# A change to a kernel

A Trainium2 kernel in raw Bass. Each change is traced through the code before it is run; then its result is given, and at the end why.

## The inputs

From the reference program:

~~~python
kernel_name = 'mk_perceiver_d1_seqx_r2_3bd1bc'
~~~

The reference program's inputs, by name, type and shape:

~~~text
x: float32 [4, 128, 512]
ctx_1024: float32 [4, 2048, 512]
mask_1x1xSxS2_ik0: int32 [1, 1, 128, 2048]
L0_xattn_Wq: float32 [512, 512]
L0_xattn_bq: float32 [512]
L0_xattn_Wk: float32 [512, 512]
L0_xattn_bk: float32 [512]
L0_xattn_Wv: float32 [512, 512]
L0_xattn_bv: float32 [512]
L0_xattn_Wo: float32 [512, 512]
L0_xattn_bo: float32 [512]
L0_attn_Wq: float32 [512, 512]
L0_attn_Wk: float32 [512, 512]
L0_attn_Wv: float32 [512, 512]
L0_attn_Wo: float32 [512, 512]
L0_attn_gamma: float32 [512]
L0_attn_beta: float32 [512]
L0_ffn_qweights: int32 [6, 512, 512]
L0_ffn_scales: float32 [6, 512, 32]
L0_ffn_biases: float32 [6, 512]
L0_ffn_lora_a: float32 [6, 32, 512]
L0_ffn_lora_b: float32 [6, 512, 32]
L0_ffn_ln_gamma: float32 [3, 512]
L0_ffn_ln_beta: float32 [3, 512]
~~~

## The kernel

This version passes the check below. Parts that the changes do not touch are left out, as marked.

~~~python
from contextlib import ExitStack
import math
import numpy as np
import concourse.bass as bass
from concourse import mybir
ALU = mybir.AluOpType
ACT = mybir.ActivationFunctionType
AX = mybir.AxisListType
F32 = mybir.dt.float32
F32R = mybir.dt.float32r
F16 = mybir.dt.float16
BF16 = mybir.dt.bfloat16
I32 = mybir.dt.int32
P = 128
B = 4
D = 512
KD = D // P
H = 16
HD = D // H
S2 = 2048
NKC = S2 // 512
NI = 2 * B
HI = H // 2
KEY_STACK = (0, 1, 0)
QUERY_STACK = (0, 0, 1)
KROWS = 3 * HD
KSLOTS = 4
VW = 3 * HD + 2
LOW, HIGH, MID = (slice(HD * n, HD * n + HD) for n in range(3))
SCALE = HD ** -0.5
NEG = -1.0e30
LN_EPS = 1e-5
PSHIFT = math.log(4096.0)
NG = HI * NKC
NT = NI * NG
NPAIR = NI * HI * 2
LEAD = 6
LAG = 2
AHEAD = 3
PTR = 4
TB = 2
TILES = (("k", 0, 0), ("v", 0, 0), ("v", 1, 0), ("k", 0, 1), ("v", 0, 1), ("k", 1, 0), ("v", 1, 1), ("k", 1, 1),
         ("v", 0, 2), ("v", 1, 2), ("k", 0, 2), ("k", 1, 2), ("k", 0, 3), ("k", 1, 3), ("v", 0, 3), ("v", 1, 3))
NTILE = len(TILES)
KTILE = {(t, c): n for n, (kind, t, c) in enumerate(TILES) if kind == "k"}
VRANK = {n: sum(kind == "v" for kind, _, _ in TILES[:n]) for n in range(NTILE)}
NV = 8
FIRST_USE = [min(n for n in range(NTILE) if TILES[n][2] == c) for c in range(NKC)]
LAST_USE = [max(n for n in range(NTILE) if TILES[n][2] == c) for c in range(NKC)]
NBLK = 3
NU = B * H // 4
DEQ = 1.0 / 7.5
WXO, WQ, WK, WV, WAO = range(5)
SLOT = [0, 1, 2, 3, 0]
NF = 2 * NBLK
FSLOT = [1, 2, 3, 0, 1, 2]
FFREE = [8, 12, 16, 20, 24, 28]
NW = NF * KD
WSTEP = [4 + 7 * j if j < NW // 2 else 107 + 7 * (j - NW // 2) for j in range(NW)]
LSTEP = [j - 28 for j in range(NW)]
RGUESS = float(0x5F3759DF - (1 << 22) - (1 << 30))
def wait(eng, sem, value):
    if not (isinstance(value, int) and value <= 0):
        eng.wait_ge(sem, value)
def tile_step(m):
    return 2 * m + 1 - AHEAD - NG
def pieces_by(step):
    return max(0, min(KD * NTILE * NI, 2 * (step + AHEAD + NG + 1)))
def chunk_step(g):
    if g < 2:
        return None
    return tile_step(NTILE * ((g - 2) // NKC) + LAST_USE[(g - 2) % NKC]) + 1
def v_rank(m):
    return NV * (m // NTILE) + VRANK[m % NTILE]
class Steps:
    def __init__(self, eng, sem, base):
        self.eng, self.sem, self.base, self.n = eng, sem, base, 0
    def mark(self, ins):
        self.n += 1
        ins.then_inc(self.sem, 1)
        return self.base + self.n
    def need(self, value):
        self.eng.wait_ge(self.sem, value)
def build(nc, x, ctxT, mask, wqT, wkT, wvT, woT, bq, bk, bv, bo,
          aqT, akT, avT, aoT, a_gamma, a_beta, fqT, fsT, f_bias, f_la, f_lbT, f_gamma, f_beta, out):
    ctx = ExitStack()
    with ctx:
        def sb(name, shape, dt, st=ctx):
            return st.enter_context(nc.sbuf_tensor(name, shape, dt))
        def sem(name):
            return ctx.enter_context(nc.semaphore(name))
        ps = ctx.enter_context(nc.psum_tensor("ps", [P, 8, 512], F32))
# ... lines 93 to 96 left out
        o_tok = sb("o_tok", [P, B, D], F32)
# ... lines 98 to 104 left out
        stats = sb("stats", [P, B, 6], F32)
        mv = sb("mv", [P, B, 2], F32)
        rs = sb("rs", [P, B], F32)
        rt = sb("rt", [P, B], F32)
        nh = sb("nh", [P, B], F32)
# ... lines 110 to 156 left out
        def f_w(j):
            return x_sb[:, j % 2]
        f_scale, f_rank = x_sb[:, 2], x_sb[:, 3]
        xn0 = sm[:, 0, :].rearrange("p (b d) -> p b d", b=B)
        mraw = sm[:, 1, :].bitcast(I32)
        wraw1 = x_sb[:].rearrange("p b d -> p (b d)").rearrange("p (a k o) -> p a k o", a=2, k=KD)
        st1.close()
        l_dram = nc.dram_tensor("lora_scratch", (NW, P, D), F32, kind="Internal").ap()
        w_dram = nc.dram_tensor("w_scratch", (NF, 2, D, D), F32, kind="Internal").ap()
        q_dram = nc.dram_tensor("q_scratch", (2, D, B * P), F32, kind="Internal").ap()
# ... lines 167 to 171 left out
        aTlo = sb("aTlo", [P, KD, D], F32R, st2)
        tok = sb("tok", [P, B, D], F32, st2)
        g32 = sb("g32", [P, KD, D], F32, st2)
        st0 = ExitStack()
# ... lines 176 to 183 left out
        vh2 = sb("vh2", [P, B, H, VW], BF16, st3)
        vrest2 = tok
        sm2 = sb("sm2", [P, 2, 4, P], F32, st3)
        pthi2 = sb("pthi2", [P, 2, 4, P], F16, st3)
# ... lines 188 to 196 left out
        s_xn = sem("xn_ready")
        s_t0 = sem("xn_transposed")
        s_t0h = sem("xnT_hi_ready")
        s_t0l = sem("xnT_lo_ready")
        s_wq_hi, s_wq_lo = sem("wq_hi_ready"), sem("wq_lo_ready")
        s_q = sem("q_mm_done")
        s_qh, s_ql = sem("q_hi_ready"), sem("q_lo_ready")
        s_w = [sem("k_weights_loaded"), sem("v_weights_loaded")]
        s_x2, s_bo = sem("x_loaded_again"), sem("out_bias_loaded")
        q_out = sem("q_stored")
        s_w_hi, s_w_lo = sem("kv_weights_hi"), sem("kv_weights_lo")
        s_c = [[sem("ctx_loaded%d_%d" % (n, k)) for k in range(KD)] for n in range(2)]
        s_c_hi, s_c_lo = [sem("ctx_hi_even"), sem("ctx_hi_odd")], sem("ctx_lo")
        kv_mm = sem("kv_mm_done")
        kv_hi = sem("kv_hi_ready")
        kv_lo = sem("kv_lo_ready")
        v_mid = sem("v_mid_ready")
        v_low = sem("v_low_ready")
        q_stack = [sem("q_stack_loaded0"), sem("q_stack_loaded1")]
        k_stack = [[sem("k_stack_loaded%d_%d" % (n, half)) for half in range(2)] for n in range(KSLOTS)]
        scores = sem("scores_done")
        masked = sem("scores_masked")
        nbias = sem("neg_max_ready")
        exps = sem("exp_done")
        tps = sem("weights_transposed")
        pt_hi, pt_lo = sem("weights_hi_ready"), sem("weights_lo_ready")
        pv = sem("pv_done")
        o_ready = sem("attn_out_ready")
        s_raw = [sem("raw_loaded0"), sem("raw_loaded1")]
        s_Whi, s_Wlo = sem("W_hi_ready"), sem("W_lo_ready")
        s_lin = sem("linear_done")
        s_T = sem("act_transposed")
        s_g = sem("act_full_ready")
        s_ah, s_al = sem("act_hi_ready"), sem("act_lo_ready")
        s_res = sem("residual_ready")
        s_tok = sem("tokens_ready")
        s_xb = sem("residual_bias_added")
        s_k2 = sem("self_k_ready")
        s_q2 = sem("self_q_ready")
        s_v1, s_vr, s_v2, s_v3 = sem("self_v_hi"), sem("self_v_rest"), sem("self_v_mid"), sem("self_v_low")
        u_s, u_m, u_nb, u_e = sem("self_scores"), sem("self_masked"), sem("self_neg_max"), sem("self_exp")
        u_t, u_h, u_l, u_pv, u_o = (sem("self_transposed"), sem("self_w_hi"), sem("self_w_lo"),
                                    sem("self_pv"), sem("self_out"))
        u_sum = sem("self_out_summed")
        s_pre = sem("vector_steps")
        s_ones2, s_h = sem("self_v_ones"), sem("h_ready")
        w_in = [sem("ffn_chunk_loaded0"), sem("ffn_chunk_loaded1")]
        w_out = [sem("ffn_chunk_stored0"), sem("ffn_chunk_stored1")]
        w_lora, w_lh, w_ls = sem("lora_loaded"), sem("lora_hi"), sem("lora_stacked")
        l_mm, l_ev = sem("lora_product"), sem("lora_product_copied")
        l_out = [sem("lora_product_stored%d" % n) for n in range(4)]
        s_vo = sem("odd_v_ones")
        w_dq, w_sc, w_ad = sem("ffn_levels"), sem("ffn_scaled"), sem("lora_added")
        w_hi, w_lo = sem("ffn_hi"), sem("ffn_lo")
        s_fw = [sem("ffn_weight_loaded%d" % n) for n in range(4)]
        s_fb, s_fbz, s_fbh, s_fbs = sem("bias_loaded"), sem("bias_rows_zero"), sem("bias_hi"), sem("bias_stacked")
        s_tab = sem("gelu_table_input")
        s_hb = sem("x_added")
        s_out, s_fin = sem("out_stored"), sem("out_ready")
        block = ctx.enter_context(nc.Block())
        ctxT_v = ctxT.rearrange("(k p) t -> p k t", p=P)
        def wview(w):
            return w.rearrange("(k p) o -> p k o", p=P)
        @block.sync
        def _(sp):
            sp.dma_start(x_sb[:], x.rearrange("(b p) d -> p b d", p=P)).then_inc(s_x, 16)
            sp.dma_start(craw[:, 1], wview(wqT)).then_inc(s_wq, 16)
            sp.dma_start(b_q[:], bq).then_inc(s_cst, 16)
            def load_kv_weights(p, into):
                for a, w in enumerate((wkT, wvT)):
                    sp.dma_start(into[:, a], wview(w)[:, :, 256 * p:256 * p + 256]).then_inc(s_w[a], 16)
            def ctx_load(g):
                i, c = g // NKC, g % NKC
                if g >= 2:
                    last = NTILE * ((g - 2) // NKC) + LAST_USE[(g - 2) % NKC]
                    sp.wait_ge(kv_mm, last + 1)
                for k in range(KD):
                    sp.dma_start(craw[:, g % 2, k], ctxT_v[:, k, (i % 4) * S2 + 512 * c:(i % 4) * S2 + 512 * c + 512]
                                 ).then_inc(s_c[g % 2][k], 16)
            ctx_load(0)
            load_kv_weights(0, wraw)
            sp.dma_start(b_k[:, :, 0:2], bk.rearrange("p (a m) -> p a m", a=2)).then_inc(s_cst, 16)
            sp.dma_start(b_v[:], bv).then_inc(s_cst, 16)
            sp.dma_start(g_a[:], a_gamma).then_inc(s_cst, 16)
            sp.dma_start(be_a[:], a_beta).then_inc(s_cst, 16)
            sp.dma_start(g_f[:], f_gamma).then_inc(s_cst, 16)
            sp.dma_start(be_f[:], f_beta).then_inc(s_cst, 16)
            sp.dma_start(mraw, mask).then_inc(s_m, 16)
            for t, src in enumerate((f_la, f_lbT)):
                for quad in range(4):
                    sp.dma_start(lora_raw[32 * quad:32 * quad + 32, t], src.rearrange("f r d -> r f d")).then_inc(w_lora, 16)
# ... lines 288 to 295 left out
            def stack_queries(q):
                wait(sp, scores, 8 * (q - 1))
                i = q // 2
                b, at = i % 4, 256 * (i // 4) + 128 * (q % 2)
                for quad, part in enumerate(QUERY_STACK):
                    sp.dma_start(qst[HD * quad:HD * quad + HD, q % 2].bitcast(F32),
                                 q_dram[part, at:at + 128, P * b:P * b + P].rearrange("(h f) t -> f h t", f=HD)
                                 ).then_inc(q_stack[q % 2], 16)
            def stack_keys(i, h, half):
                sp.wait_ge(kv_lo, NTILE * i + KTILE[h // 4, 2 * half + 1] + 1)
                wait(sp, scores, 2 * HI * i + 2 * (h - KSLOTS) + half + 1)
                j, s = h % 4, slice(1024 * half, 1024 * half + 1024)
                for quad, part in enumerate(KEY_STACK):
                    sp.dma_start(kst[HD * quad:HD * quad + HD, j, s].bitcast(F32),
                                 kparts[HD * j:HD * j + HD, part, h // 4, s].bitcast(F32)
                                 ).then_inc(k_stack[j][half], 16)
            def load_raw(n):
                if n >= 2:
                    sp.wait_ge(s_Wlo, n - 1)
                sp.dma_start(raw[:, n % 2], wview((woT, aqT, akT, avT, aoT)[n])).then_inc(s_raw[n % 2], 16)
            def lora_store(j):
                sp.wait_ge(l_ev, j + 1)
                sp.dma_start(l_dram[j], x_sb[:, j % 4]).then_inc(l_out[j % 4], 16)
            def ffn_chunk_load(j):
                if j == 0:
                    for n in range(4):
                        sp.wait_ge(l_out[n], 16 * (NW // 4))
                if j == NW // 2:
                    sp.wait_ge(s_w_lo, 4)
                wait(sp, w_out[j % 2], 32 * (j // 2))
                wait(sp, w_ad, j)
                f, rows = j // KD, slice(P * (j % KD), P * (j % KD) + P)
                sp.dma_start(f_w(j).bitcast(I32), fqT[f, rows]).then_inc(w_in[j % 2], 16)
                sp.dma_start(f_scale, fsT[f, rows]).then_inc(w_in[j % 2], 16)
                sp.dma_start(f_rank, l_dram[j]).then_inc(w_in[j % 2], 16)
            def ffn_chunk_store(j):
                f, rows = j // KD, slice(P * (j % KD), P * (j % KD) + P)
                sp.wait_ge(w_lo, j + 1)
                sp.dma_start(w_dram[f, 0, rows], f_hi[:, j % 2].bitcast(F32)).then_inc(w_out[j % 2], 16)
                sp.dma_start(w_dram[f, 1, rows], f_w(j)).then_inc(w_out[j % 2], 16)
# ... lines 336 to 386 left out
        def _(pool):
# ... lines 388 to 391 left out
            nc.gpsimd.memset(is_low[:], 0.0).then_inc(s_tab, 1)
            pool.wait_ge(s_tab, 2)
            nc.gpsimd.affine_select(out=is_low[:, 2:3], in_=is_low[:, 2:3], compare_op=ALU.not_equal, fill=-1.0, base=-1,
                                    pattern=[[0, 1]], channel_multiplier=1).then_inc(s_tab, 1)
            for n, (quad, t) in enumerate(((1, 0), (3, 0), (2, 1), (3, 1))):
                pool.wait_ge(s_tab, n + 3)
                nc.gpsimd.memset(is_low[32 * quad:32 * quad + 32, t:t + 1], -1.0).then_inc(s_tab, 1)
            pool.wait_ge(s_tab, 7)
            nc.gpsimd.memset(vh[0][:, :, :, 3 * HD:VW], 1.0).then_inc(s_id, 1)
            pool.wait_ge(s_id, 4)
            nc.gpsimd.affine_select(out=ident[:], in_=ident[:], compare_op=ALU.not_equal, fill=1.0, base=0,
                                    pattern=[[-1, P]], channel_multiplier=1).then_inc(s_id, 1)
            nc.gpsimd.affine_select(out=causal[:], in_=causal[:], compare_op=ALU.is_ge, fill=NEG, base=0,
                                    pattern=[[-1, P]], channel_multiplier=1).then_inc(s_id, 1)
            nc.gpsimd.affine_select(out=rowmask[:], in_=rowmask[:], compare_op=ALU.is_ge, fill=0.0, base=0,
                                    pattern=[[-HD, 4]], channel_multiplier=1).then_inc(s_id, 1)
            pool.wait_ge(s_id, 7)
            nc.gpsimd.affine_select(out=rowmask[:], in_=rowmask[:], compare_op=ALU.is_ge, fill=0.0, base=HD - 1,
                                    pattern=[[HD, 4]], channel_multiplier=-1).then_inc(s_id, 1)
            pool.wait_ge(s_wq_hi, 1)
            pool.wait_ge(s_wq_hi, 1)
            nc.gpsimd.tensor_tensor(clo[:, 1], craw[:, 1], chi[:, 1].bitcast(F32), ALU.subtract).then_inc(s_wq_lo, 1)
            def kv_weights_lo(p, a, source):
                pool.wait_ge(s_w_hi, 2 * p + a + 1)
                nc.gpsimd.tensor_tensor(wlo[:, a], source[:, a], whi[:, a].bitcast(F32), ALU.subtract).then_inc(s_w_lo, 1)
            def ctx_lo(g):
                for k in range(KD):
                    pool.wait_ge(s_c_hi[g % 2], KD * (g // 2) + k + 1)
                    nc.gpsimd.tensor_tensor(clo[:, g % 2, k], craw[:, g % 2, k], chi[:, g % 2, k].bitcast(F32),
                                            ALU.subtract).then_inc(s_c_lo, 1)
            def low_part(m):
                i, (_, t, c) = m // NTILE, TILES[m % NTILE]
                pool.wait_ge(v_mid, v_rank(m) + 1)
                v = vh[i % 2][:, 4 * c + 2 * t:4 * c + 2 * t + 2]
                nc.gpsimd.tensor_tensor(v[:, :, :, LOW],
                                        rest[:, v_rank(m) % 2].rearrange("p (a h c) -> p a h c", a=2, c=HD),
                                        v[:, :, :, MID], ALU.subtract).then_inc(v_low, 1)
            def ffn_scaled(j):
                pool.wait_ge(w_in[j % 2], 48 * (j // 2 + 1))
                nc.gpsimd.tensor_scalar(f_w(j), f_w(j).bitcast(I32), DEQ, -1.0, ALU.mult, ALU.add).then_inc(w_dq, 1)
                pool.wait_ge(w_dq, j + 1)
                nc.gpsimd.tensor_tensor(f_w(j), f_w(j), f_scale, ALU.mult).then_inc(w_sc, 1)
            def ffn_added(j):
                pool.wait_ge(w_sc, j + 1)
                nc.gpsimd.tensor_tensor(f_w(j), f_w(j), f_rank, ALU.add).then_inc(w_ad, 1)
            def ffn_high(j):
                pool.wait_ge(w_ad, j + 1)
                wait(pool, w_out[j % 2], 32 * (j // 2))
                nc.gpsimd.tensor_copy(f_hi[:, j % 2], f_w(j)).then_inc(w_hi, 1)
            def ffn_low(j):
                pool.wait_ge(w_hi, j + 1)
                nc.gpsimd.tensor_tensor(f_w(j).bitcast(F32R), f_w(j), f_hi[:, j % 2].bitcast(F32),
                                        ALU.subtract).then_inc(w_lo, 1)
            kv_weights_lo(0, 0, wraw)
            ctx_lo(0)
            kv_weights_lo(0, 1, wraw)
            ctx_lo(1)
            for n in range(-NG - AHEAD, NG * (NI - 1)):
                for m in range(NTILE * NI):
                    if TILES[m % NTILE][0] == "v" and tile_step(m) + 2 == n:
                        low_part(m)
                if n == tile_step(4 * NTILE - 1) + 1:
                    kv_weights_lo(1, 0, wraw1)
                    kv_weights_lo(1, 1, wraw1)
                for g in range(2, NKC * NI):
                    if chunk_step(g) + 2 == n:
                        ctx_lo(g)
                if n == LSTEP[NW - 1] + 1:
                    pool.wait_ge(l_mm, NW)
                    nc.gpsimd.memset(vh[1][:, :, :, 3 * HD:VW], 1.0).then_inc(s_vo, 1)
                for j in range(NW):
                    if n == WSTEP[j] - 3:
                        ffn_scaled(j)
                    if n == WSTEP[j] - 2:
                        ffn_added(j)
                    if n == WSTEP[j] - 1:
                        ffn_high(j)
                    if n == WSTEP[j]:
                        ffn_low(j)
            pool.wait_ge(s_x2, 16)
            pool.wait_ge(s_bo, 16)
            for b in range(B):
                nc.gpsimd.tensor_tensor(x_sb[:, b], x_sb[:, b], bo_bc, ALU.add).then_inc(s_xb, 1)
            def weight_lo(n):
                pool.wait_ge(s_Whi, n + 1)
                if n == 0:
                    pool.wait_ge(pv, NG * (NI - 1))
                nc.gpsimd.tensor_tensor(Wlo[:, SLOT[n]], raw[:, n % 2], Whi[:, SLOT[n]].bitcast(F32),
                                        ALU.subtract).then_inc(s_Wlo, 1)
            for n in (WXO, WQ, WK):
                weight_lo(n)
            pool.wait_ge(o_ready, 6 * NI)
            nc.gpsimd.memset(vh2[:, :, :, 3 * HD:VW], 1.0).then_inc(s_ones2, 1)
            nc.gpsimd.memset(fb_st[:].bitcast(F32), 0.0).then_inc(s_fbz, 1)
            nc.gpsimd.memset(ones2[:].bitcast(F32), 1.0).then_inc(s_ones2, 1)
            weight_lo(WV)
            weight_lo(WAO)
            for b in range(B):
                pool.wait_ge(s_v2, b + 1)
                nc.gpsimd.tensor_tensor(vh2[:, b, :, 2 * HD:3 * HD],
                                        vrest2[:, b % 2].rearrange("p (h c) -> p h c", c=HD),
                                        vh2[:, b, :, HD:2 * HD], ALU.subtract).then_inc(s_v3, 1)
            for u in range(NU):
                pool.wait_ge(u_sum, 2 * (u + 1))
                nc.gpsimd.tensor_tensor(o_tok[:, u // 4, P * (u % 4):P * (u % 4) + P].rearrange("p (h c) -> p h c", c=HD),
                                        osum2[:, u % 2], rc2[:, u % 2].unsqueeze(2).broadcast_to([P, 4, HD]),
                                        ALU.mult).then_inc(u_o, 1)
            for b in range(B):
                pool.wait_ge(s_T, 12 + 8 * (NBLK - 1) + (b + 1))
                nc.gpsimd.tensor_tensor(h_tok[:, b], h_tok[:, b], x_sb[:, b], ALU.add).then_inc(s_hb, 1)
        def split_product(out_ap, pairs, last_sem=None):
            n = len(pairs)
            for k, (lh, ll, rh, rl) in enumerate(pairs):
                nc.tensor.matmul(out_ap, lh, rh, start=(k == 0), stop=False)
                nc.tensor.matmul(out_ap, lh, rl, start=False, stop=False)
                mm = nc.tensor.matmul(out_ap, ll, rh, start=False, stop=(k == n - 1))
            if last_sem is not None:
                mm.then_inc(last_sem, 1)
        def ksl(m):
            return slice(P * m, P * m + P)
        @block.tensor
        def _(pe):
            pe.wait_ge(s_id, 5)
            pe.wait_ge(s_xn, 1)
            for k in range(KD):
                for b in range(B):
                    mm = nc.tensor.transpose(ps[:, k, ksl(b)], xn0[:, b, ksl(k)], ident[:])
                mm.then_inc(s_t0, 1)
            pe.wait_ge(s_wq_lo, 1)
            pe.wait_ge(s_t0l, KD)
            pe.wait_ge(s_wq_lo, 1)
            pe.wait_ge(s_t0l, KD)
            for m in range(KD):
                split_product(ps[:, 4 + m], [(chi[:, 1, k, ksl(m)], clo[:, 1, k, ksl(m)], xnT_hi[:, k], xnT_lo[:, k])
                                             for k in range(KD)], s_q)
            def kv_part(m, k):
                i, (kind, t, c) = m // NTILE, TILES[m % NTILE]
                g = NKC * i + c
                buf = g % 2
                bank = ps[:, 2 + m % 2]
                opens = m % NTILE == FIRST_USE[c]
                if k == 0:
                    if m >= 2:
                        pe.wait_ge(kv_lo, m - 1)
                    else:
                        pe.wait_ge(s_qh, KD)
                        pe.wait_ge(s_ql, KD)
                    if m % (4 * NTILE) in (0, 1):
                        pe.wait_ge(s_w_lo, 2 * (i // 4) + m % (4 * NTILE) + 1)
                if kind == "k":
                    if opens:
                        pe.wait_ge(s_c_lo, KD * g + k + 1)
                    nc.tensor.matmul(bank, whi[:, 0, k, ksl(t)], chi[:, buf, k], start=(k == 0), stop=False)
                    nc.tensor.matmul(bank, wlo[:, 0, k, ksl(t)], chi[:, buf, k], start=False, stop=False)
                    mm = nc.tensor.matmul(bank, whi[:, 0, k, ksl(t)], clo[:, buf, k], start=False, stop=(k == KD - 1))
                else:
                    a, first = k // 2, 2 * (k % 2)
                    out_ap, q = bank[:, 256 * a:256 * a + 256], 2 * t + a
                    for kk in (first, first + 1):
                        if opens and a == 0:
                            pe.wait_ge(s_c_lo, KD * g + kk + 1)
                        nc.tensor.matmul(out_ap, chi[:, buf, kk, ksl(q)], whi[:, 1, kk], start=(kk == 0), stop=False)
# ... lines 554 to 557 left out
            def score(p):
                i, h, half = p // (2 * HI), p // 2 % HI, p % 2
                wait(pe, masked, p)
                if h % 4 == 0 and half == 0:
                    pe.wait_ge(q_stack[h // 4], 48 * (i + 1))
                pe.wait_ge(k_stack[h % KSLOTS][half], 48 * (HI // KSLOTS * i + h // KSLOTS + 1))
                for c in range(2):
                    mm = nc.tensor.matmul(ps[:, c], qst[0:KROWS, h // 4, h % 4],
                                          kst[0:KROWS, h % KSLOTS, 1024 * half + 512 * c:1024 * half + 512 * c + 512],
                                          start=True, stop=True)
                mm.then_inc(scores, 1)
            def transposes(n):
                h, t = n // NKC, n % NKC
                if t % 2 == 0:
                    pe.wait_ge(exps, 2 * h + t // 2 + 1)
                wait(pe, pt_lo, n - TB + 1)
                for y in range(4):
                    mm = nc.tensor.transpose(ps[:, 4 + n % TB, ksl(y)], sm[:, h % 2, ksl(4 * t + y)], ident[:])
                mm.then_inc(tps, 1)
            def weighted(n):
                i, h, t = n // NG, n // NKC % HI, n % NKC
                pe.wait_ge(pt_lo, n + 1)
                if n % NG == 0:
                    pe.wait_ge(v_low, NV * (i + 1))
                    if i == 1:
                        pe.wait_ge(s_vo, 1)
                if t == 0 and h % 4 == 0:
                    wait(pe, o_ready, 6 * (i - 1) + 3 * (h // 4) + 2)
                at = VW * (h % 4)
                acc, acc_lo = ps[:, 6 + h // 4, at:at + VW], ps[:, 6 + h // 4, at + HD:at + VW]
                for y in range(4):
                    v = vh[i % 2][:, 4 * t + y, h, :]
                    nc.tensor.matmul(acc, pthi[:, n % PTR, y], v, start=(t == 0 and y == 0), stop=False)
                    mm = nc.tensor.matmul(acc_lo, ptlo[:, n % PTR, y], v[:, HD:VW], start=False, stop=(t == 3 and y == 3))
                mm.then_inc(pv, 1)
            def lora_product(j):
                f, k = j // KD, j % KD
                pe.wait_ge(w_ls, 2 * (f + 1))
                wait(pe, l_ev, j - 3)
                nc.tensor.matmul(ps[:, 4 + j % 4], lora[:, 0, f, ksl(k)], lora[:, 1, f], start=True, stop=True).then_inc(l_mm, 1)
            for n in range(-NG - AHEAD, NT + LAG):
                if (n + LEAD) % 2 == 0 and 0 <= n + LEAD < 2 * NPAIR:
                    score((n + LEAD) // 2)
                if n == 0:
# ... lines 602 to 610 left out
            def transpose_tile(src, b, base):
                wait(pe, s_al, base + (b + 1) - B)
                for k in range(KD):
                    mm = nc.tensor.transpose(ps[:, b, ksl(k)], src[:, b, ksl(k)], ident[:])
                mm.then_inc(s_T, 1)
            def linear_tile(b, slot, base, bias=None):
                pe.wait_ge(s_al, base + (b + 1))
                if bias is not None:
                    nc.tensor.matmul(ps[:, 4 + b], ones2[:], fb_st[:, bias], start=True, stop=False)
                for k in range(KD):
                    lh, ll = aThi[:, k, ksl(b)], aTlo[:, k, ksl(b)]
                    nc.tensor.matmul(ps[:, 4 + b], lh, Whi[:, slot, k], start=(k == 0 and bias is None), stop=False)
                    nc.tensor.matmul(ps[:, 4 + b], lh, Wlo[:, slot, k], start=False, stop=False)
                    mm = nc.tensor.matmul(ps[:, 4 + b], ll, Whi[:, slot, k], start=False, stop=(k == KD - 1))
                mm.then_inc(s_lin, 1)
            def token_linear(transposed, slot, base, bias=None, ahead=None):
                for b in range(B):
                    linear_tile(b, slot, base, bias)
                    if b < 2:
                        transposed(b + 2)
                    elif ahead is not None:
                        ahead(b - 2)
            def feature_linear(slot, free_sem):
                for m in range(KD):
                    if free_sem is not None:
                        pe.wait_ge(free_sem, m + 1)
                    split_product(ps[:, 4 + m], [(Whi[:, slot, k, ksl(m)], Wlo[:, slot, k, ksl(m)], aThi[:, k], aTlo[:, k])
                                                 for k in range(KD)], s_lin)
            def attention_out_tile(b):
                pe.wait_ge(o_ready, 6 * (HI // 2 + b + 1))
                if b == 0:
                    pe.wait_ge(masked, NPAIR)
                transpose_tile(o_tok, b, 0)
            def normed_tile(b):
                pe.wait_ge(s_tok, b + 1)
                transpose_tile(tok, b, 4)
            pe.wait_ge(s_Wlo, 1)
# ... lines 648 to 690 left out
            def self_out_tile(b):
                pe.wait_ge(s_tok, 4 + b + 1)
                transpose_tile(tok, b, 8)
            def h_tile(blk, b):
                pe.wait_ge(s_h, 4 * blk + (b + 1))
                transpose_tile(h_tok, b, 12 + 8 * blk)
# ... lines 697 to 701 left out
            for blk in range(NBLK):
                def gelu_tile(b):
                    pe.wait_ge(s_tok, 8 + 4 * blk + (b + 1))
                    transpose_tile(tok, b, 16 + 8 * blk)
                for f in (2 * blk, 2 * blk + 1):
# ... lines 707 to 713 left out
        def _(act):
            def ident_bias(out_ap, in_ap, bias_ap):
                return nc.scalar.activation(out_ap, in_ap, ACT.Identity, bias=bias_ap)
# ... lines 717 to 725 left out
            def ctx_hi(g):
                for k in range(KD):
                    act.wait_ge(s_c[g % 2][k], 16 * (g // 2 + 1))
                    nc.scalar.copy(chi[:, g % 2, k], craw[:, g % 2, k]).then_inc(s_c_hi[g % 2], 1)
# ... lines 730 to 743 left out
            def mid_part(m):
                i, (_, t, c) = m // NTILE, TILES[m % NTILE]
                act.wait_ge(kv_lo, m + 1)
                nc.scalar.copy(vh[i % 2][:, 4 * c + 2 * t:4 * c + 2 * t + 2, :, MID],
                               rest[:, v_rank(m) % 2].rearrange("p (a h c) -> p a h c", a=2, c=HD)).then_inc(v_mid, 1)
            def exp_half(p):
                act.wait_ge(nbias, p // 2 + 1)
                h, half = p // 2, p % 2
                s = sm[:, h % 2, 1024 * half:1024 * half + 1024]
                nc.scalar.activation(s, s, ACT.Exp, bias=nb[:, h % 2, 0:1], scale=SCALE).then_inc(exps, 1)
            def weights_hi(n):
                act.wait_ge(tps, n + 1)
                wait(act, pv, n - PTR + 1)
                nc.scalar.copy(pthi[:, n % PTR], ps[:, 4 + n % TB].rearrange("p (y q) -> p y q", y=4)).then_inc(pt_hi, 1)
            def lora_high(u):
                act.wait_ge(w_lora, 128)
                wait(act, w_ls, u - 1)
                nc.scalar.copy(f_hi[:, u % 2], lora_raw[:, u % 2, u // 2]).then_inc(w_lh, 1)
            def lora_copy(j):
                act.wait_ge(l_mm, j + 1)
                if j == 0:
                    act.wait_ge(s_xn, 1)
                wait(act, l_out[j % 4], 16 * (j // 4))
                nc.scalar.copy(x_sb[:, j % 4], ps[:, 4 + j % 4]).then_inc(l_ev, 1)
# ... lines 768 to 786 left out
            def head_view(ap):
                return ap.rearrange("p (h c) -> p h c", c=HD)
            def tile_view(ap, b):
                return ap[:, :, P * b:P * b + P]
            def bank_view(b):
                return ps[:, b].rearrange("p (k t) -> p k t", k=KD)
            def high_tile(b, base):
                act.wait_ge(s_T, base + (b + 1))
                nc.scalar.copy(tile_view(aThi, b), bank_view(b)).then_inc(s_ah, 1)
            for b in range(B):
                act.wait_ge(s_T, b + 1)
                for k in range(KD):
                    ins = ident_bias(aThi[:, k, P * b:P * b + P], bank_view(b)[:, k], b_v[:, k:k + 1])
                ins.then_inc(s_ah, 1)
            for b in range(B):
                high_tile(b, 4)
            for m in range(KD):
                act.wait_ge(s_lin, 4 + m + 1)
                for j in range(4):
                    ins = nc.scalar.activation(qz2[:, m, j], ps[:, 4 + m], ACT.Copy, scale=rowmask[:, j:j + 1])
                ins.then_inc(s_q2, 1)
            for b in range(B + 1):
                if b < B:
# ... lines 810 to 814 left out
            for n in range(NU + 2):
# ... lines 816 to 820 left out
                if n < NU:
                    act.wait_ge(u_nb, n + 1)
                    for j in range(4):
                        ins = nc.scalar.activation(sm2[:, n % 2, j], sm2[:, n % 2, j], ACT.Exp, bias=nb[:, n % 2, j:j + 1])
                    ins.then_inc(u_e, 1)
            for b in range(B):
                act.wait_ge(s_T, 8 + b + 1)
                for k in range(KD):
                    ins = nc.scalar.activation(g32[:, k, P * b:P * b + P], bank_view(b)[:, k], ACT.Identity,
                                               scale=g_a[:, k:k + 1], bias=be_a[:, k:k + 1])
                ins.then_inc(s_g, 1)
                if b == 1:
                    act.wait_ge(s_fb, 16)
# ... lines 834 to 836 left out
            for blk in range(NBLK):
                for b in range(B):
                    high_tile(b, 12 + 8 * blk)
                for b in range(B):
                    act.wait_ge(s_T, 16 + 8 * blk + (b + 1))
                    for k in range(KD):
                        ins = nc.scalar.activation(g32[:, k, P * b:P * b + P], bank_view(b)[:, k], ACT.Gelu,
                                                   scale=g_f[:, blk, k:k + 1], bias=be_f[:, blk, k:k + 1])
                    ins.then_inc(s_g, 1)
        @block.vector
        def _(dve):
            chain = [0]
            def mark(ins):
                chain[0] += 1
                ins.then_inc(s_vec, 1)
                return chain[0]
            def link(ins):
                dve.wait_ge(s_vec, mark(ins))
            def kv_weights_hi(p, a, source):
                dve.wait_ge(s_w[a], 16 * (p + 1))
                wait(dve, kv_mm, 4 * NTILE * p)
                nc.vector.tensor_copy(whi[:, a], source[:, a]).then_inc(s_w_hi, 1)
            def ctx_hi(g):
                for k in range(KD):
                    dve.wait_ge(s_c[g % 2][k], 16 * (g // 2 + 1))
                    nc.vector.tensor_copy(chi[:, g % 2, k], craw[:, g % 2, k]).then_inc(s_c_hi[g % 2], 1)
# ... lines 863 to 866 left out
                def step(make):
                    for n, c in enumerate(cols):
                        need(last[n])
                        last[n] = mark(make(c))
# ... lines 871 to 876 left out
            def weight_hi(n):
                dve.wait_ge(s_raw[n % 2], 16 * (n // 2 + 1))
                if n <= WV:
                    dve.wait_ge(kv_mm, NTILE * NI)
                else:
                    dve.wait_ge(s_lin, 4)
                nc.vector.tensor_copy(Whi[:, SLOT[n]], raw[:, n % 2]).then_inc(s_Whi, 1)
# ... lines 884 to 888 left out
            for b in range(B):
                ins = nc.vector.tensor_scalar(xn0[:, b], x_sb[:, b], mv[:, b, 0:1], rs[:, b:b + 1],
                                              ALU.subtract, ALU.mult)
            ins.then_inc(s_xn, 1)
            kv_weights_hi(0, 0, wraw)
            ctx_hi(0)
            kv_weights_hi(0, 1, wraw)
            for k in range(KD):
                dve.wait_ge(s_t0h, k + 1)
                nc.vector.tensor_tensor(xnT_lo[:, k], ps[:, k], xnT_hi[:, k].bitcast(F32), ALU.subtract).then_inc(s_t0l, 1)
            dve.wait_ge(s_m, 16)
            link(nc.vector.tensor_scalar(mbias[:], mraw, 0.0, NEG, ALU.is_equal, ALU.mult))
# ... lines 901 to 904 left out
            for m in range(KD):
                dve.wait_ge(s_qh, m + 1)
                nc.vector.scalar_tensor_tensor(out=qparts[:, 1, m], in0=ps[:, 4 + m], scalar=b_q[:, m:m + 1],
                                               in1=qparts[:, 0, m].bitcast(F32),
                                               op0=ALU.add, op1=ALU.subtract).then_inc(s_ql, 1)
            dve.wait_ge(s_id, 4)
            def rest_part(m):
# ... lines 912 to 914 left out
                if kind == "k":
                    ks = slice(512 * c, 512 * c + 512)
                    nc.vector.scalar_tensor_tensor(out=kparts[:, 1, t, ks], in0=bank, scalar=b_k[:, i // 4, t:t + 1],
                                                   in1=kparts[:, 0, t, ks].bitcast(F32), op0=ALU.add,
                                                   op1=ALU.subtract).then_inc(kv_lo, 1)
                else:
                    wait(dve, v_low, v_rank(m) - 1)
                    nc.vector.tensor_tensor(rest[:, v_rank(m) % 2].rearrange("p (a h c) -> p a h c", a=2, c=HD),
                                            bank.rearrange("p (a h c) -> p a h c", a=2, c=HD),
                                            vh[i % 2][:, 4 * c + 2 * t:4 * c + 2 * t + 2, :, HIGH],
                                            ALU.subtract).then_inc(kv_lo, 1)
            def mask_half(p):
                h, half = p // 2, p % 2
# ... lines 928 to 936 left out
                if half:
                    dve.wait_ge(masked, p + 1)
                    nc.vector.tensor_scalar(nb[:, h % 2, 0:1], mx[:, h % 2, 1:2], -SCALE, PSHIFT,
                                            ALU.mult, ALU.add).then_inc(nbias, 1)
            def weights_lo(n):
                dve.wait_ge(pt_hi, n + 1)
                nc.vector.tensor_tensor(ptlo[:, n % PTR], ps[:, 4 + n % TB].rearrange("p (y q) -> p y q", y=4),
                                        pthi[:, n % PTR], ALU.subtract).then_inc(pt_lo, 1)
            def normalise(i, g):
                dve.wait_ge(pv, NG * i + 16 * (g + 1))
                acc = ps[:, 6 + g, 0:4 * VW].rearrange("p (h w) -> p h w", h=4)
                nc.vector.reciprocal(rc[:], acc[:, :, 3 * HD]).then_inc(o_ready, 1)
                nc.vector.tensor_reduce(osum[:], acc[:, :, 0:3 * HD].rearrange("p h (s c) -> p h c s", s=3),
                                        AX.X, ALU.add).then_inc(o_ready, 1)
                dve.wait_ge(o_ready, 6 * i + (3 * g + 2))
                at = (i % 4) * D + (i // 4) * 256 + P * g
                nc.vector.scalar_tensor_tensor(out=o_tok[:].rearrange("p b d -> p (b d)")[:, at:at + P],
                                               in0=osum[:].rearrange("p h c -> p (h c)"),
                                               scalar=nanfix[:, 3:4],
                                               in1=rc[:].unsqueeze(2).broadcast_to([P, 4, HD]),
                                               op0=ALU.mult, op1=ALU.mult).then_inc(o_ready, 1)
            def lora_stack(u):
                dve.wait_ge(w_lh, u + 1)
                nc.vector.scalar_tensor_tensor(out=lora[:, u % 2, u // 2], in0=f_hi[:, u % 2].bitcast(F32),
                                               scalar=is_low[:, u % 2:u % 2 + 1], in1=lora_raw[:, u % 2, u // 2],
                                               op0=ALU.mult, op1=ALU.add).then_inc(w_ls, 1)
            dve.wait_ge(s_tab, 7)
            for n in range(-NG - AHEAD, NT + LAG + 1):
                if (n + LEAD) % 2 == 0 and 0 <= n + LEAD < 2 * NPAIR:
                    mask_half((n + LEAD) // 2)
                if n == tile_step(4 * NTILE - 1) + 1:
# ... lines 968 to 979 left out
                if 0 <= n - (LSTEP[0] - 4) < 2 * NF:
                    lora_stack(n - (LSTEP[0] - 4))
                if n >= 16 and (n - LAG) % 16 == 0:
                    normalise((n - LAG - 16) // NG, (n - LAG - 16) // 16 % 2)
            def tile_view(ap, b):
                return ap[:, :, P * b:P * b + P]
            def low_tile(b, base, bias=None):
                dve.wait_ge(s_ah, base + (b + 1))
                bank = ps[:, b].rearrange("p (k t) -> p k t", k=KD)
                if bias is None:
                    ins = nc.vector.tensor_tensor(tile_view(aTlo, b), bank, tile_view(aThi, b).bitcast(F32), ALU.subtract)
                else:
                    for k in range(KD):
                        t = slice(P * b, P * b + P)
                        ins = nc.vector.scalar_tensor_tensor(out=aTlo[:, k, t], in0=bank[:, k], scalar=bias[:, k:k + 1],
                                                             in1=aThi[:, k, t].bitcast(F32), op0=ALU.add, op1=ALU.subtract)
                ins.then_inc(s_al, 1)
            def both_parts(steps, b, base):
                dve.wait_ge(s_g, base + (b + 1))
                steps.need(steps.mark(nc.vector.tensor_copy(tile_view(aThi, b), tile_view(g32, b))))
                nc.vector.tensor_tensor(tile_view(aTlo, b), tile_view(g32, b), tile_view(aThi, b).bitcast(F32),
                                        ALU.subtract).then_inc(s_al, 1)
            class Norm:
                def __init__(self, steps, src, dst, done):
                    self.steps, self.src, self.dst, self.done, self.seen = steps, src, dst, done, {}
                def stats(self, b, made=None):
                    if made is not None:
                        self.steps.need(made)
                    self.seen[b] = self.steps.mark(nc.vector.bn_stats(stats[:, b], self.src(b)))
                def finish(self, tiles):
                    s = self.steps
                    for b in tiles:
                        s.need(self.seen[b])
                        last = s.mark(nc.vector.bn_aggr(mv[:, b], stats[:, b]))
                    s.need(last)
                    rstd(s.mark, s.need, tiles)
                    for b in tiles:
                        nc.vector.tensor_scalar(self.dst[:, b], self.src(b), mv[:, b, 0:1], rs[:, b:b + 1],
                                                ALU.subtract, ALU.mult).then_inc(self.done, 1)
            def token_stage(steps, parts, produce, norm=None, ahead=None):
                for b in range(B):
                    made = produce(b)
                    if norm is not None:
                        norm.stats(b, None if made is None else steps.mark(made))
                    if b < 2:
                        parts(b + 2)
                    if b == 2 and norm is not None:
                        norm.finish((b,))
                    if b >= 2 and ahead is not None:
                        ahead(b - 2)
                    if b != 2 and norm is not None:
                        norm.finish((b,))
            def residual_tile(base, need_bias=False):
                def produce(b):
                    if need_bias:
                        dve.wait_ge(s_xb, b + 1)
                    dve.wait_ge(s_lin, base + b + 1)
                    return nc.vector.tensor_tensor(x_sb[:, b], ps[:, 4 + b], x_sb[:, b], ALU.add)
                return produce
            steps = Steps(dve, s_pre, 0)
            norm = Norm(steps, lambda b: x_sb[:, b], tok, s_tok)
            low_tile(0, 0, b_v)
            low_tile(1, 0, b_v)
            token_stage(steps, lambda b: low_tile(b, 0, b_v), residual_tile(0, True), norm,
                        ahead=lambda b: low_tile(b, 4))
            low_tile(2, 4)
            low_tile(3, 4)
            weight_hi(WV)
            for m in range(KD):
                dve.wait_ge(s_lin, 8 + m + 1)
                nc.vector.tensor_scalar(kT2[:, m], ps[:, 4 + m], SCALE, None, ALU.mult).then_inc(s_k2, 1)
                if m == 0:
                    weight_hi(WAO)
            for b in range(B):
                dve.wait_ge(s_v1, b + 1)
                if b >= 2:
                    dve.wait_ge(s_v3, b - 1)
                nc.vector.tensor_tensor(vrest2[:, b % 2].rearrange("p (h c) -> p h c", c=HD),
                                        ps[:, 4 + b].rearrange("p (h c) -> p h c", c=HD),
                                        vh2[:, b, :, 0:HD], ALU.subtract).then_inc(s_vr, 1)
            for n in range(NU + 4):
                if n < NU:
                    dve.wait_ge(u_s, n + 1)
                    wait(dve, u_t, n - 1)
                    wait(dve, u_nb, n - 1)
                    for j in range(4):
                        ins = nc.vector.tensor_tensor_reduce(sm2[:, n % 2, j], ps[:, 2 + n % 2, P * j:P * j + P],
                                                             causal[:], 1.0, 3.0 * NEG, ALU.add, ALU.max,
                                                             mx2[:, n % 2, j:j + 1])
                    ins.then_inc(u_m, 1)
                    dve.wait_ge(u_m, n + 1)
                    nc.vector.tensor_scalar(nb[:, n % 2], mx2[:, n % 2], -1.0, PSHIFT, ALU.mult, ALU.add).then_inc(u_nb, 1)
                if 0 <= n - 2 < NU:
                    u = n - 2
                    dve.wait_ge(u_h, u + 1)
                    nc.vector.tensor_tensor(ptlo2[:, u % 2], ps[:, u % 2].rearrange("p (j q) -> p j q", j=4),
                                            pthi2[:, u % 2], ALU.subtract).then_inc(u_l, 1)
                if 0 <= n - 4 < NU:
                    u = n - 4
                    dve.wait_ge(u_pv, u + 1)
                    wait(dve, u_o, u - 1)
                    acc = ps[:, 6 + u % 2, 0:4 * VW].rearrange("p (h w) -> p h w", h=4)
                    nc.vector.reciprocal(rc2[:, u % 2], acc[:, :, 3 * HD]).then_inc(u_sum, 1)
                    nc.vector.tensor_reduce(osum2[:, u % 2], acc[:, :, 0:3 * HD].rearrange("p h (s c) -> p h c s", s=3),
                                            AX.X, ALU.add).then_inc(u_sum, 1)
            norm = Norm(steps, lambda b: o_tok[:, b], tok, s_tok)
            for b in range(B):
                dve.wait_ge(u_o, 4 * (b + 1))
                norm.stats(b)
                norm.finish((b,))
            norm = Norm(steps, lambda b: x_sb[:, b], h_tok, s_h)
            both_parts(steps, 0, 0)
            both_parts(steps, 1, 0)
            dve.wait_ge(s_fbh, 1)
            nc.vector.scalar_tensor_tensor(out=fb_st[0:2], in0=fb_hi.bitcast(F32), scalar=is_low[0:2, 2:3],
                                           in1=fb_raw[:], op0=ALU.mult, op1=ALU.add).then_inc(s_fbs, 1)
            token_stage(steps, lambda b: both_parts(steps, b, 0), residual_tile(16), norm,
                        ahead=lambda b: low_tile(b, 8))
            for blk in range(NBLK):
                last = blk == NBLK - 1
                def first(b):
                    dve.wait_ge(s_lin, 20 + 8 * blk + (b + 1))
                def second(b):
                    if last:
                        dve.wait_ge(s_hb, b + 1)
                    dve.wait_ge(s_lin, 24 + 8 * blk + (b + 1))
                    ins = nc.vector.tensor_tensor(h_tok[:, b], ps[:, 4 + b], h_tok[:, b], ALU.add)
                    ins.then_inc(s_fin if last else s_h, 1)
                norm = Norm(steps, lambda b: ps[:, 4 + b], tok, s_tok)
                token_stage(steps, lambda b: low_tile(b, 8 + 4 * blk), first, norm,
                            ahead=lambda b: both_parts(steps, b, 4 + 4 * blk))
                token_stage(steps, lambda b: both_parts(steps, b, 4 + 4 * blk), second, None,
                            ahead=None if last else (lambda b: low_tile(b, 12 + 4 * blk)))
def kernel(**inputs):
    import concourse.bacc as bacc
    from concourse.bass_utils import run_bass_kernel_spmd
    nc = bacc.Bacc("TRN2", target_bir_lowering=False, num_devices=1, dynamic_dma_scratch_size=1024)
    g = {k: np.asarray(v) for k, v in inputs.items()}
    def cols(v):
        return v.reshape(KD, P).T
    av = g["L0_attn_Wv"].reshape(HD, H, D).transpose(1, 0, 2).reshape(D, D)
    fq = g["L0_ffn_qweights"]
    data = {
        "x": g["x"].reshape(B * P, D),
        "ctxT": g["ctx_1024"].reshape(B * S2, D).T,
        "mask": g["mask_1x1xSxS2_ik0"].reshape(P, S2),
        "wqT": g["L0_xattn_Wq"].T, "wkT": g["L0_xattn_Wk"].T, "wvT": g["L0_xattn_Wv"].T, "woT": g["L0_xattn_Wo"].T,
        "bq": cols(g["L0_xattn_bq"]), "bk": cols(g["L0_xattn_bk"]), "bv": cols(g["L0_xattn_bv"]),
        "bo": g["L0_xattn_bo"],
        "aqT": g["L0_attn_Wq"].T, "akT": g["L0_attn_Wk"].T, "avT": av.T, "aoT": g["L0_attn_Wo"].T,
        "a_gamma": cols(g["L0_attn_gamma"]), "a_beta": cols(g["L0_attn_beta"]),
        "fqT": fq.transpose(0, 2, 1), "fsT": np.repeat(g["L0_ffn_scales"].transpose(0, 2, 1), 16, axis=1),
        "f_bias": g["L0_ffn_biases"],
        "f_la": g["L0_ffn_lora_a"], "f_lbT": g["L0_ffn_lora_b"].transpose(0, 2, 1),
        "f_gamma": g["L0_ffn_ln_gamma"].reshape(NBLK, KD, P).transpose(2, 0, 1),
# ... lines 1135 to 1137 left out
    for name, a in data.items():
        a = np.ascontiguousarray(a)
        arrays["in_" + name] = a
        args[name] = nc.dram_tensor("in_" + name, a.shape, mybir.dt.from_np(a.dtype), kind="ExternalInput").ap()
    args["out"] = nc.dram_tensor("out", (B * P, D), F32, kind="ExternalOutput").ap()
# ... lines 1143 to 1146 left out
~~~

## The check

Each version is built for the chip and then run in the instruction-level simulator with its race detector on. The run must end, and the outputs must be finite and agree with the reference within bounds. A version can fail by a data race, a semaphore race, a deadlock, NaN or inf, wrong values, a read of memory that it has not written, or a refusal by the build. The simulator fills memory that was never written with NaN and refuses most reads of bytes that still belong to an earlier tile.

## Change 1, to the kernel above

~~~diff
--- before.py
+++ after.py
@@ -239,6 +239,7 @@
                                     sem("self_pv"), sem("self_out"))
         u_sum = sem("self_out_summed")
         s_pre = sem("vector_steps")
+        n_st, n_step = sem("attn_out_statistics"), sem("rstd_steps_on_pool")
         s_ones2, s_h = sem("self_v_ones"), sem("h_ready")
         w_in = [sem("ffn_chunk_loaded0"), sem("ffn_chunk_loaded1")]
         w_out = [sem("ffn_chunk_stored0"), sem("ffn_chunk_stored1")]
@@ -491,11 +492,28 @@
                 nc.gpsimd.tensor_tensor(vh2[:, b, :, 2 * HD:3 * HD],
                                         vrest2[:, b % 2].rearrange("p (h c) -> p h c", c=HD),
                                         vh2[:, b, :, HD:2 * HD], ALU.subtract).then_inc(s_v3, 1)
+            def rstd_step(ins):
+                rstd_steps[0] += 1
+                ins.then_inc(n_step, 1)
+                pool.wait_ge(n_step, rstd_steps[0])
+            rstd_steps = [0]
+            def attention_out_rstd(b):
+                c = slice(b, b + 1)
+                pool.wait_ge(n_st, 2 * (b + 1))
+                rstd_step(nc.gpsimd.tensor_scalar(nh[:, c], mv[:, b, 1:2], LN_EPS, -0.5, ALU.add, ALU.mult))
+                rstd_step(nc.gpsimd.tensor_scalar(rs[:, c].bitcast(I32), nh[:, c].bitcast(I32), -0.5, RGUESS,
+                                                  ALU.mult, ALU.add))
+                for _ in range(3):
+                    rstd_step(nc.gpsimd.tensor_scalar(rt[:, c], rs[:, c], rs[:, c], nh[:, c], ALU.mult, ALU.mult))
+                    rstd_step(nc.gpsimd.tensor_scalar(rs[:, c], rt[:, c], 1.5, rs[:, c], ALU.add, ALU.mult))
             for u in range(NU):
+                if u >= 6 and u % 4 == 2:
+                    attention_out_rstd(u // 4 - 1)
                 pool.wait_ge(u_sum, 2 * (u + 1))
                 nc.gpsimd.tensor_tensor(o_tok[:, u // 4, P * (u % 4):P * (u % 4) + P].rearrange("p (h c) -> p h c", c=HD),
                                         osum2[:, u % 2], rc2[:, u % 2].unsqueeze(2).broadcast_to([P, 4, HD]),
                                         ALU.mult).then_inc(u_o, 1)
+            attention_out_rstd(B - 2)
             for b in range(B):
                 pool.wait_ge(s_T, 12 + 8 * (NBLK - 1) + (b + 1))
                 nc.gpsimd.tensor_tensor(h_tok[:, b], h_tok[:, b], x_sb[:, b], ALU.add).then_inc(s_hb, 1)
@@ -1082,11 +1100,21 @@
                     nc.vector.reciprocal(rc2[:, u % 2], acc[:, :, 3 * HD]).then_inc(u_sum, 1)
                     nc.vector.tensor_reduce(osum2[:, u % 2], acc[:, :, 0:3 * HD].rearrange("p h (s c) -> p h c s", s=3),
                                             AX.X, ALU.add).then_inc(u_sum, 1)
+                if n in (8, 12, 16):
+                    b = n // 4 - 2
+                    dve.wait_ge(u_o, 4 * (b + 1))
+                    nc.vector.bn_stats(stats[:, b], o_tok[:, b]).then_inc(n_st, 1)
+                    dve.wait_ge(n_st, 2 * b + 1)
+                    nc.vector.bn_aggr(mv[:, b], stats[:, b]).then_inc(n_st, 1)
+                if n in (11, 15, 19):
+                    b = (n + 1) // 4 - 3
+                    dve.wait_ge(n_step, 8 * (b + 1))
+                    nc.vector.tensor_scalar(tok[:, b], o_tok[:, b], mv[:, b, 0:1], rs[:, b:b + 1],
+                                            ALU.subtract, ALU.mult).then_inc(s_tok, 1)
             norm = Norm(steps, lambda b: o_tok[:, b], tok, s_tok)
-            for b in range(B):
-                dve.wait_ge(u_o, 4 * (b + 1))
-                norm.stats(b)
-                norm.finish((b,))
+            dve.wait_ge(u_o, 4 * B)
+            norm.stats(B - 1)
+            norm.finish((B - 1,))
             norm = Norm(steps, lambda b: x_sb[:, b], h_tok, s_h)
             both_parts(steps, 0, 0)
             both_parts(steps, 1, 0)
~~~

### Trace

1. The diff, hunk by hunk.
 - Semaphores: `n_st` and `n_step` are added.
 - Pool: a helper `rstd_step`, and `attention_out_rstd(b)`, which writes `nh[:, b]`, `rs[:, b]` and `rt[:, b]` and reads `mv[:, b, 1:2]`. It is called inside the `u` loop when `u >= 6 and u % 4 == 2`, and once after the loop with `B - 2`.
 - Vector, in the `n` loop: at n = 8, 12, 16, `bn_stats`/`bn_aggr` on `stats`, `mv` and `o_tok`. At n = 11, 15, 19, the normalise into `tok[:, b]`, which increments `s_tok`.
 - Vector, after the loop: only tile B-1 = 3 is still done by `norm.stats`/`norm.finish`.

2. Trip values on Vector. `NU = B * H // 4` = 16, so n runs 0..19. For n = 8, 12, 16, `b = n // 4 - 2` gives 0, 1, 2. For n = 11, 15, 19, `(n + 1) // 4 - 3` gives 0, 1, 2. Tile 3 follows with `dve.wait_ge(u_o, 4 * B)` = 16. All four tiles are covered once and `s_tok` rises in tile order 0, 1, 2, 3.

3. `n_st` counts. For b = 0 `bn_stats` makes 1, `dve.wait_ge(n_st, 1)`, and `bn_aggr` makes 2. For b = 1 they make 3 and 4, for b = 2 they make 5 and 6. Pool waits for `2 * (b + 1)` = 2, 4, 6. Only Vector increments it, and the Trainium skill's PSUM page states that the Vector queue is strict FIFO. The same-engine read of `stats` has its own semaphore wait, which the skill's VectorE page requires. No fault in this semaphore.

4. Pool trips. Among u = 0..15 the test `u >= 6 and u % 4 == 2` holds at u = 6, 10, 14. The argument `u // 4 - 1` is 0 at u = 6, 1 at u = 10 and 2 at u = 14. After the loop, `attention_out_rstd(B - 2)` is `attention_out_rstd(2)`. So tile 2 is computed twice: at u = 14, and again after u = 15. Each call makes 2 + 3 * 2 = 8 increments, so `n_step` stands at 8, 16, 24 after the loop calls and at 32 after the extra one.

5. Does anything deadlock? Pool at u = 6 needs `n_st` 2, made at Vector n = 8 after `u_o` 4, which is u = 3 on Pool and is already behind. Vector at n = 11 needs `n_step` 8, made before Pool's u = 6 product; Pool got there with `u_sum` 12, made at n = 9. Vector at n = 12 handles u = 8 with `wait(dve, u_o, 7)`, then `u_o` 8. Those are Pool's u = 6 and 7, with `u_sum` 16 made at n = 11. Pool at u = 14 needs `n_st` 6, made at n = 16 after `u_o` 12, whose `u_sum` 24 comes at n = 15. Vector at n = 19 needs `n_step` 24, from u = 14, which needs only `u_sum` 28 for u = 13, made at n = 17. No cycle.

6. Arithmetic of the helper. `nh` = -0.5(v + eps). As an integer its bits are bits(v) - 2^23 - 2^31, and times -0.5 that is 2^30 + 2^22 - bits/2. Adding `RGUESS` leaves 0x5F3759DF - bits/2, the known first guess. Then `rt` = y·y·nh and `rs` = (rt + 1.5)·y, three times. Every step waits on its own count, which covers reads after writes on Pool. The operands are SBUF float32 or int32, with [P, 1] scalars of one dtype, and none is in PSUM. The Trainium skill does not say anything against pointer scalars on Pool.

7. Is the early write of `tok` safe, since `vrest2 = tok`? `vrest2[:, b % 2]` uses tok tiles 0 and 1. Their last readers are ACT's mid copies, which Pool observes through `s_v2`, and Pool's subtracts incrementing `s_v3`, which precede the `u` loop on Pool. Vector writes `tok[:, 0]` only after `n_step` 8 from later Pool instructions. Pool's per-instruction completion is joined over its cores, and a subtract on a partition range precedes the later step on the same core. `u_o` carries the same order. This closes.

8. The latest earlier users of `nh`, `rs`, `rt`: Vector's norm of the first residual, before its n loop. Pool's first write to column 0 comes after `n_st` 2, incremented by a later Vector instruction. Ordered. The body of `rstd` is left out; its tile 3 call is passed `tiles` = (3,), while Pool touches columns 0 to 2.

9. Now the second `attention_out_rstd(2)` against Vector's read at n = 19. Vector side:
 - at n = 19, `tensor_reduce` for u = 15 makes `u_sum` 32;
 - then `dve.wait_ge(n_step, 8 * (b + 1))` with b = 2, that is 24;
 - then `tensor_scalar(tok[:, b], o_tok[:, b], mv[:, b, 0:1], rs[:, b:b + 1], ...)`, reading `rs[:, 2]`.
 Pool side:
 - at u = 15, wait `u_sum` 32, product, `u_o` 16;
 - then `attention_out_rstd(2)`: wait `n_st` 6, met since n = 16;
 - step 25 writes `nh[:, 2]`, step 26 writes `rs[:, 2]` with the raw guess, and steps 28, 30, 32 write it again.

10. Could some wait order these? Pool would have to wait for something made at or after the normalise. Its newest observation of Vector is `u_sum` 32, incremented just before that normalise; `n_st` 6 is older. Pool does not wait on `s_tok` here. In the other direction, Vector would need `n_step` >= 26 or more to be after the write, but it waits for 24. `dve.wait_ge(u_o, 16)` is met before step 25 and comes after the read. So Vector's read of `rs[:, 2]` and Pool's writes of `rs[:, 2]` are unordered on every schedule.

11. The same stray call also has no waiter afterwards: 32 in `n_step` is never waited for. Vector's next norm, over `x_sb`, calls `finish` for tile 2 and its `tensor_scalar` reads `rs[:, 2]`. The path there has waits such as `s_lin` and `s_g`, which come from tokens rather than from steps 25 to 32. Another unordered pair on the same column, later.

12. PSUM banks under the earlier `s_tok`. `transpose_tile(tok, b, 8)` writes bank b. Banks 0 and 1 are read by Vector for `ptlo2`. The PE lines placing `self_out_tile` are left out, so that place is not judged.

13. Weighing. Counts, arithmetic, `tok` reuse and progress hold. The deciding fault is the call after the loop: the loop already serves tile 2 at u = 14, so Pool rewrites `rs[:, 2]` with nothing ordering it against Vector's normalise at n = 19. The rewritten end value is the same, so wrong numbers would depend on timing, but the unordered overlap does not. The forecast is a data race on `rs[:, 2:3]`.

Verdict before the run: it fails with a data race (chance of passing: 5 in 100).

### Result

The version failed with a data race.

~~~text
RaceCondition: Single-core race (core 0)
WRITE(rs) without proper synchronization with prior op READ(rs) which is DVE instruction #1171, but this WRITE is only synchronized with DVE instructions through #1170.
Prior Instruction I-14402 : DVE TensorScalarPtr wait:S[rstd_steps_on_pool]>=24 out=[dt.float32@tok_set+1024:[[2048, 128], [1, 512]]] in=[dt.float32@o_tok_set+1024:[[2048, 128], [1, 512]], dt.float32@mv_set+4:[[8, 128], [1, 1]], dt.float32@rs_set+2:[[4, 128], [1, 1]]] op0=AluOpType.subtract reverse0=False op1=AluOpType.mult reverse1=False apply_transpose=False is_tensor_scalar_addr=False is_scalar_tensor_tensor=False is_tensor_tensor_scan=False negate_second_output=False  update:S[tokens_ready]++1
Current Instruction I-2023 :  PL TensorScalarPtr wait:S[rstd_steps_on_pool]>=25 out=[dt.int32@rs_set+2:[[4, 128], [1, 1]]] in=[dt.int32@nh_set+2:[[4, 128], [1, 1]], -0.5, 519526879] op0=AluOpType.mult reverse0=False op1=AluOpType.add reverse1=False apply_transpose=False is_tensor_scalar_addr=False is_scalar_tensor_tensor=False is_tensor_tensor_scan=False negate_second_output=False  update:S[rstd_steps_on_pool]++1
~~~

## Trying a fix

Steps 9 and 10 found this fault. The reader, DVE #1171, waits for count 24 and reads `rs_set+2`; Pool's I-2023, waiting for 25, is step 26, the raw-guess write from `attention_out_rstd(B - 2)`. Pool is ordered only through #1170. The repeated call must go.

~~~diff
--- before.py
+++ after.py
@@ -514,5 +514,4 @@
                                         osum2[:, u % 2], rc2[:, u % 2].unsqueeze(2).broadcast_to([P, 4, HD]),
                                         ALU.mult).then_inc(u_o, 1)
-            attention_out_rstd(B - 2)
             for b in range(B):
                 pool.wait_ge(s_T, 12 + 8 * (NBLK - 1) + (b + 1))
~~~

Tile 2 keeps its call at u = 14, so `n_step` ends at 24, exactly what Vector waits for at n = 19. No later Pool write reaches `rs[:, 2]`, and Vector's next norm follows that wait. Tile 3 stays on Vector. The main risk is the left-out Tensor lines: `s_tok` now rises before Vector's loop ends, although its waits for the attention banks likely keep them safe. A pass is expected. Chance of passing: 92 in 100.

The patched version passed the check.

The pass confirms that the loop's three calls serve tiles 0, 1 and 2 and that Vector's count of 24 covers the last Pool write of `rs`; the patched version was not run on a chip. The patch cures the fault, adds no wait and gives up no part of the change. The forecast's "likely" about the attention banks guessed at left-out Tensor lines; the pass agrees with it but does not show those lines. No other printed place repeats a tile.

## Why change 1 failed

The rule comes from the code and the race message: a write on one engine must be ordered, directly or through a chain of waits, after an earlier read of the same bytes on another engine. Before the change, the norm of these tiles ran on Vector, and `finish` passed the `Steps` waits to `rstd`, whose body is partly left out. The Trainium skill's architecture page says that engines run in parallel and synchronise only through semaphores, so the order is missing on the chip too. A raw guess read there would spoil tile 2; no run shows whether the timing ever allows it.

The trace in hindsight. Steps 4, 9 and 10 decided it.

Step 11 is false in "32 in `n_step` is never waited for": `rstd_step` itself does `pool.wait_ge(n_step, rstd_steps[0])`, so Pool waits for 32; no Vector wait does. Its later unordered pair stands and is absent from the patched version, where 24 is the last step.

Step 13 is too strong in "The rewritten end value is the same": that holds only while `mv[:, 2]` keeps the `o_tok` statistics, which the later norm over `x_sb` rewrites.

Step 7 rested partly on left-out ACT lines, and step 12 left its place unjudged; the pass supports the ordering of both in the simulator only.

To carry over. When a per-tile computation moves to another engine inside a loop with a call after it, list which tile each call handles. A repeated tile can write its buffer again beyond the count that the consumer waits for, and that write races unless another wait orders it against the consumer's read.
